# A change to a kernel

A Trainium2 kernel in raw Bass. Each change is traced through the code before it is run; then its result is given, and at the end why.

## The inputs

The reference program's inputs, by name, type and shape:

~~~text
x: float32 [4, 512, 256]
ctx_512: float32 [4, 1601, 128]
L0_attn_Wq: float32 [256, 1024]
L0_attn_Wk: float32 [256, 256]
L0_attn_Wv: float32 [256, 256]
L0_attn_Wconv: float32 [1536, 4]
L0_attn_Wa: float32 [256, 16]
L0_attn_Walpha: float32 [256, 16]
L0_attn_Wb: float32 [256, 4]
L0_attn_A_log: float32 [16]
L0_attn_dt_bias: float32 [16]
L0_attn_norm_w: float32 [64]
L0_attn_Wo: float32 [1024, 256]
L0_xattn_Wq: float32 [256, 256]
L0_xattn_bq: float32 [256]
L0_xattn_Wk: float32 [128, 256]
L0_xattn_bk: float32 [256]
L0_xattn_Wv: float32 [128, 256]
L0_xattn_bv: float32 [256]
L0_ffn_Wr: float32 [8, 256]
L0_ffn_br: float32 [8]
L0_ffn_W1: float32 [8, 1024, 256]
L0_ffn_b1: float32 [8, 1024]
L0_ffn_W2: float32 [8, 256, 1024]
L0_ffn_b2: float32 [8, 256]
L0_ffn_gamma: float32 [256]
L0_ffn_beta: float32 [256]
L1_attn_Wqkv: float32 [768, 256]
L1_attn_bqkv: float32 [768]
L1_attn_Wproj: float32 [256, 256]
L1_attn_bproj: float32 [256]
L1_attn_qn_w: float32 [16]
L1_attn_kn_w: float32 [16]
L1_xattn_Wk: float32 [256, 256]
L1_xattn_bk: float32 [256]
L1_xattn_Wq: float32 [256, 256]
L1_xattn_bq: float32 [256]
L1_xattn_Wv: float32 [256, 256]
L1_xattn_bv: float32 [256]
L1_xattn_Wck: float32 [128, 256]
L1_xattn_bck: float32 [256]
L1_xattn_Wcq: float32 [256, 256]
L1_xattn_bcq: float32 [256]
L1_xattn_Wcv: float32 [128, 256]
L1_xattn_bcv: float32 [256]
L1_xattn_Wp: float32 [256, 256]
L1_xattn_bp: float32 [256]
L1_ffn_W_in: float32 [256, 1024]
L1_ffn_b_in: float32 [1024]
L1_ffn_W_out: float32 [1024, 256]
L1_ffn_b_out: float32 [256]
~~~

## The kernel

This version passes the check below. Parts that the changes do not touch are left out, as marked.

~~~python
from contextlib import ExitStack
import numpy as np
import concourse.bass as bass
from concourse import mybir
F32 = mybir.dt.float32
BF16 = mybir.dt.bfloat16
ALU = mybir.AluOpType
ACT = mybir.ActivationFunctionType
AX = mybir.AxisListType.X
RMAX = bass.bass_isa.ReduceOp.max
P = 128
B, T, D = 4, 512, 256
TT = T // P
NT = B * TT
KD = D // P
LN_EPS = 1e-5
EPS = 1e-6
EXP_LN = "natural_log_exp_and_others"
NEG = -1e30
PRIMED = 1
# ... lines 21 to 27 stand in the diff
CLAST = LC - (CT - 1) * P
H, HD, SH = 16, 16, 32
NG = 4
SW = 4 * SH
E, F = 8, 1024
FT = F // P
class Chain:
    def __init__(self, eng, sem, per):
        self.eng, self.sem, self.per, self.n, self.k = eng, sem, per, 0, 0
    def begin(self, n):
        self.n, self.k = n, 0
    def done(self, ins):
        ins.then_inc(self.sem, 1)
        self.k += 1
    def wait(self):
        self.eng.wait_ge(self.sem, self.n * self.per + self.k)
    def link(self, ins):
        self.done(ins)
        self.wait()
    def end(self):
        assert self.k == self.per, (self.sem, self.k)
class Core:
    pass
def bc(ap, shape):
    return ap.to_broadcast(shape)
def tools(nc, ctx, stage):
    def sb(name, shape, dt=F32):
        return ctx.enter_context(nc.sbuf_tensor(f"{stage}_{name}", shape, dt))
    def ps(name, shape, dt=F32):
        return ctx.enter_context(nc.psum_tensor(f"{stage}_{name}", shape, dt))
    def sem(name):
        return nc.alloc_semaphore(f"{stage}_{name}")
    return sb, ps, sem
def constants(nc, k, x_in, ctx):
    sb, ps, sem = tools(nc, ctx, "c")
# ... lines 63 to 67 left out
    k.tri = sb("tri", [P, P])
# ... lines 69 to 93 left out
class Norm:
    def __init__(self, nc, k, sb, sem):
# ... lines 96 to 102 left out
        self.xT = sb("ln_xT", [P, KD, T])
        self.s_bn, self.s_mv, self.s_ln, self.s_rstd = (sem(f"ln_{x}") for x in ("bn", "mv", "log", "rstd"))
        self.s_xn, self.s_turned, self.s_xT = (sem(f"ln_{x}") for x in ("xn", "turned", "xT"))
# ... lines 106 to 112 left out
    def rstd_of(self, act, n):
        act.wait_ge(self.s_mv, n * TT + TT)
        act.activation(self.lnv[:], self.mv[:, :, 1], ACT.Ln, bias=self.k.ln_eps[:]).then_inc(self.s_ln, 1)
        act.wait_ge(self.s_ln, n + 1)
        act.activation(self.rstd[:], self.lnv[:], ACT.Exp, scale=-0.5).then_inc(self.s_rstd, 1)
    def scale(self, dve, b, n):
# ... lines 119 to 128 left out
    def keep(self, dve, n, two_banks):
        dve.wait_ge(self.s_turned, n * TT * KD + TT * KD)
        dve.tensor_copy(self.xT[:], two_banks[:]).then_inc(self.s_xT, 1)
class WholeNorm:
    def __init__(self, k, sb, sem, xn, xT, banks):
        self.k, self.xn, self.xT, self.banks = k, xn, xT, banks
        self.st, self.mv = sb("ln_st", [P, NT, 6]), sb("ln_mv", [P, NT, 2])
        self.lnv, self.rstd_, self.spare = sb("ln_lnv", [P, NT]), sb("ln_rstd", [P, NT]), sb("ln_spare", [P, 1])
        self.s_bn, self.s_mv, self.s_ln, self.s_rstd, self.s_xn, self.s_turned, self.s_xT = (
            sem(f"ln_{x}") for x in ("bn", "mv", "log", "rstd", "xn", "turned", "xT"))
# ... lines 139 to 144 left out
    def rstd(self, act):
        act.wait_ge(self.s_mv, NT)
        act.activation(self.lnv[:], self.mv[:, :, 1], ACT.Ln, bias=self.k.ln_eps[:]).then_inc(self.s_ln, 1)
        act.wait_ge(self.s_ln, 1)
        act.activation(self.rstd_[:], self.lnv[:], ACT.Exp, scale=-0.5).then_inc(self.s_rstd, 1)
    def scale(self, dve):
# ... lines 151 to 165 left out
    def keep(self, dve, b):
        dve.wait_ge(self.s_turned, b + 1)
        dve.tensor_copy(self.xT[:, :, b * T:(b + 1) * T], self.two_banks(b)).then_inc(self.s_xT, 1)
def gated_attention(nc, k, d):
    ctx = ExitStack()
# ... lines 171 to 190 stand in the diff
        X0 = sb("X0", [P, TT, 2, P])
        X1 = sb("X1", [P, TT, 2, P])
        Xs = sb("Xs", [P, TT, 2, P])
        kT = sb("kT", [P, T])
        vT = sb("vT", [HK, T])
        sq = sb("sq", [P, G4 * TT * HK])
        ssk, lnk, nk, nke, rk = (sb(x, [P, TT]) for x in ("ssk", "lnk", "nk", "nke", "rk"))
        KKV = sb("KKV", [P, TT, 3 * HK])
# ... lines 199 to 201 left out
        KVw = sb("KVw", [P, TT - 1, 2, 2, 2 * HK])
        Hs = sb("Hs", [P, TT - 1, 2, 2 * HK])
        Hb = sb("Hb", [P, TT - 1, 2, 2, 2, HK])
        Wm = sb("Wm", [P, 2, 2, 2, 2, P])
        o = sb("o", [P, TT, G4, HK])
        on = sb("on", [P, TT, G4, HK])
# ... lines 208 to 214 stand in the diff
        s_silu, s_kvt, s_ssk, s_nk, s_kn, s_v, s_kT, s_kTc = (
            sem(x) for x in ("silu", "kvt", "ssk", "nk", "kn", "v", "kT", "kTc"))
        s_KVw, s_st, s_H, s_W, s_Wm, s_Y, s_X, s_Xs = (
            sem(x) for x in ("KVw", "st", "H", "W", "Wm", "Y", "X", "Xs"))
# ... lines 219 to 224 stand in the diff
        vps = bank[:, 5, 0:TT * HK].rearrange("p (c f) -> p c f", c=TT)
        Eps = bank[:, 6:8, :].rearrange("p a (c i t) -> p (a c) i t", c=2, i=2)
        st = bank[:, 6:8, :].rearrange("p a (c i f) -> p (a c) i f", c=2, i=2)
# ... lines 228 to 230 left out
            return bank[:, 4 + cc, :].rearrange("p (c i t) -> p c i t", c=2, i=2)
        O = bank[:, 6:8, :].rearrange("p a (c i q f) -> p (a c) i q f", c=2, i=2, q=2)
        with nc.Block() as block:
# ... lines 234 to 253 stand in the diff
                        M = P if m < 3 else HK
                        for h in range(KD):
                            mm = pe.matmul(bank[0:M, m, :], w[:, h, m * P:m * P + M], ln.xT[:, h, :],
# ... lines 257 to 285 stand in the diff
                        for q in range(2):
                            pe.matmul(bank[:, 2 * cc + q, :], k.identb[:],
                                      bc(k.mask_kq[:].unsqueeze(1), [P, 4, P]), start=True, stop=False)
                            for c in range(2):
                                for i in range(2):
                                    mm = pe.matmul(pair(cc)[:, q, c, i, :],
                                                   bc(g[:, 2 * cc + c, 2 * i + q:2 * i + q + 1], [P, P]),
                                                   k.tri[:], start=False, stop=c == 1 and i == 1)
                        mm.then_inc(s_D, 1)
                    pe.wait_ge(s_kn, n + 1)
                    for c in range(TT):
                        pe.transpose(kps[:, c, :], KKV[:, c, 0:P], k.ident[:]).then_inc(s_kT, 1)
                    pe.wait_ge(s_Ee, n + 1)
                    for c in range(TT - 1):
                        pe.wait_ge(s_KVw, n * (TT - 1) + c + 1)
                        for q in range(2):
                            mm = pe.matmul(st[q * HK:(q + 1) * HK, c], KKV[:, c, 0:HK],
# ... lines 303 to 306 left out
                    for r in range(3):
# ... lines 308 to 316 left out
                        for cc in range(2):
# ... lines 318 to 323 left out
                            for c in range(2 * cc, 2 * cc + 2):
# ... lines 325 to 334 left out
                                else:
                                    for i in range(2):
# ... lines 337 to 341 left out
                                        for q in range(2):
                                            mm = pe.matmul(O[:, c, i, q], Wm[:, cc, q, c % 2, i, :],
                                                           KKV[:, c, P:], start=c == 0, stop=True,
                                                           skip_group_check=True)
                            mm.then_inc(s_Y if r < 2 else s_O, 1)
                def out(n):
                    pe.wait_ge(s_on, n + 1)
                    for h in range(2):
                        for c in range(TT):
                            pe.transpose(bank[:, 4 + h, c * P:(c + 1) * P],
                                         on[:, c, 2 * h:2 * h + 2, :].rearrange("p a f -> p (a f)"),
                                         k.ident[:]).then_inc(s_oT, 1)
                    pe.wait_ge(s_oTc, n + 1)
                    pe.wait_ge(s_wos, n + 1 + PRIMED)
                    for c in range(TT):
                        for h in range(2):
                            mm = pe.matmul(bank[:, 6 + c // 2, (c % 2) * D:(c % 2 + 1) * D], oT[:, h, c, :],
                                           wos[:, h, :], start=h == 0, stop=h == 1)
                    mm.then_inc(s_out, 1)
                with pe.Fori(0, B) as b:
# ... lines 362 to 367 stand in the diff
                        attend(n)
                        project(n + 1)
                        out(n)
                    attend(b * HKV + (HKV - 1))
                    out(b * HKV + (HKV - 1))
            @block.vector
            def _(dve):
# ... lines 375 to 396 stand in the diff
                                cv[0:M, m, lag:], ALU.mult, ALU.add)
                        if lag == KW - 1:
# ... lines 399 to 426 stand in the diff
                    own.link(dve.reciprocal(rk[:], nke[:]))
                    dve.tensor_tensor(KKV[:, :, 0:P], kps, bc(rk[:].unsqueeze(2), [P, TT, P]), ALU.mult)\
                       .then_inc(s_kn, 1)
                    dve.wait_ge(s_G, n + 1)
                    dve.tensor_scalar(negG[:].rearrange("p c h -> p (c h)"), bank[:, 3, 0:TT * G4], -1.0, None,
                                      ALU.mult).then_inc(s_Gc, 1)
                    dve.wait_ge(s_wo, n * 16 + 16)
                    dve.tensor_scalar(wos[:], wo[:], normw[:], None, ALU.mult).then_inc(s_wos, 1)
                    dve.wait_ge(s_kn, n + 1)
                    dve.wait_ge(s_v, n + 1)
                    for c in range(TT - 1):
                        if c % 2 == 0:
                            dve.wait_ge(s_De, n * 2 + c // 2 + 1)
                        for q in range(2):
                            ins = dve.tensor_tensor(
                                KVw[:, c, q], bc(KKV[:, c, HK:].unsqueeze(1), [P, 2, P]),
                                bc(Dm[:, c // 2, q, c % 2, :, P - 1:P], [P, 2, P]), ALU.mult)
                        ins.then_inc(s_KVw, 1)
                    dve.wait_ge(s_silu, n * 4 + 4)
# ... lines 446 to 450 left out
                    for c in range(1, TT - 1):
                        for i in range(2):
                            ins = dve.scalar_tensor_tensor(Hs[:, c, i, :], Hs[:, c - 1, i, :],
                                                           Ed[:, c, i, P - 1:P], st[:, c, i, :],
                                                           ALU.mult, ALU.add)
                        ins.then_inc(s_H, 1)
                        if c < TT - 2:
                            dve.wait_ge(s_H, n * 3 + c + 1)
                    for r in range(3):
# ... lines 460 to 462 left out
                        for cc in range(2 if r < 2 else 0):
                            dve.wait_ge(s_Y, n * 4 + 2 * r + cc + 1)
                            dve.scalar_tensor_tensor(
                                X1[:, 2 * cc:2 * cc + 2].rearrange("p c i t -> p (c i t)"), bank[:, 4 + cc, :],
                                -DAMP, X0[:, 2 * cc:2 * cc + 2].rearrange("p c i t -> p (c i t)"),
                                ALU.mult, ALU.add).then_inc(s_X, 1)
                            dve.wait_ge(s_X, n * 4 + 2 * r + cc + 1)
                            lo = max(1, 2 * cc)
                            dve.tensor_tensor(Xs[:, lo:2 * cc + 2], X1[:, lo:2 * cc + 2], Ed[:, lo:2 * cc + 2],
# ... lines 472 to 521 stand in the diff
                        if m < 2:
                            act.activation(X0[:, :, m, :], cv[:, m, :].rearrange("p (c t) -> p c t", c=TT),
                                           ACT.Silu).then_inc(s_silu, 1)
                        else:
                            M, to = (P, kT) if m == 2 else (HK, vT)
                            act.activation(to[:], cv[0:M, m, :], ACT.Silu).then_inc(s_silu, 1)
# ... lines 528 to 538 stand in the diff
                                             accum_out=ssk[:, c:c + 1])
                    own.link(ins)
                    own.link(act.activation(lnk[:], ssk[:], ACT.Ln, bias=k.tiny[:]))
                    act.activation(nk[:], lnk[:], ACT.Exp, scale=0.5).then_inc(s_nk, 1)
                    act.wait_ge(s_E, n * 8 + 8)
                    act.activation(Ed[:].rearrange("p c i t -> p (c i t)"),
                                   bank[:, 6:8, :].rearrange("p a n -> p (a n)"), ACT.Exp).then_inc(s_Ee, 1)
                    act.wait_ge(s_Gc, n + 1)
                    for cc in range(2):
                        act.wait_ge(s_D, n * 2 + cc + 1)
                        for q in range(2):
                            for c in range(2):
                                for i in range(2):
                                    h = 2 * i + q
                                    ins = act.activation(Dm[:, cc, q, c, i, :], pair(cc)[:, q, c, i, :], ACT.Exp,
                                                         bias=negG[:, 2 * cc + c, h:h + 1])
                        ins.then_inc(s_De, 1)
                    act.wait_ge(s_kT, n * 4 + 4)
                    for q in range(2):
                        part = slice(q * HK, (q + 1) * HK)
                        ins = act.activation(kTn[part, q], kps[part], ACT.Copy)
                    ins.then_inc(s_kTc, 1)
                    for c in range(TT - 1):
                        act.wait_ge(s_H, n * 3 + c + 1)
                        for q in range(2):
                            part = slice(q * HK, (q + 1) * HK)
                            ins = act.activation(Hb[part, c, :, :, q, :],
                                                 Hs[part, c].rearrange("p i (a f) -> p i a f", a=2), ACT.Copy)
                        ins.then_inc(s_Hb, 1)
                def out(n):
                    act.wait_ge(s_o, n + 1)
                    act.activation(sq[:], o[:].rearrange("p c h f -> p (c h f)"), ACT.Square).then_inc(s_sq, 1)
                    act.wait_ge(s_ss, n + 1)
                    own.link(act.activation(lno[:], sso[:], ACT.Ln, bias=k.eps[:], scale=1.0 / HK))
# ... lines 573 to 579 stand in the diff
                        attend(n)
                        out(n)
                        silus(n + 1)
                    attend(b * HKV + (HKV - 1))
                    out(b * HKV + (HKV - 1))
def context_attention(nc, k, d):
    ctx = ExitStack()
    with ctx:
        sb, ps, sem = tools(nc, ctx, "ca")
        ln = Norm(nc, k, sb, sem)
        wq = sb("wq", [P, KD, D])
        wk, wv = sb("wk", [P, D]), sb("wv", [P, D])
# ... lines 592 to 601 left out
        bank = ps("bank", [P, 8, 512])
        s_w, s_c = sem("w"), sem("c")
        s_kp, s_k, s_qp, s_q, s_vp, s_v = (sem(x) for x in ("kp", "k", "qp", "q", "vp", "v"))
        s_S, s_m, s_e, s_tp, s_t, s_o, s_r, s_x = (sem(x) for x in ("S", "m", "e", "tp", "t", "o", "r", "x"))
# ... lines 606 to 609 left out
        with nc.Block() as block:
            @block.sync
            def _(sp):
# ... lines 613 to 616 left out
                sp.dma_start(wv[:], d["ca_wv"]).then_inc(s_w, 16)
# ... lines 618 to 622 left out
            def _(pe):
                pe.sem_inc(s_vp, PRIMED)
                pe.wait_ge(s_w, 6 * 16)
                with pe.Fori(0, B) as b:
# ... lines 627 to 663 left out
                    for t in range(TT):
# ... lines 665 to 669 left out
                        for g, (at, count) in enumerate(groups):
                            if t or g >= 2:
                                pe.wait_ge(s_t, (b * TT + t) * 4 + g - 1)
# ... lines 673 to 678 left out
                        for g, (at, count) in enumerate(groups):
                            pe.wait_ge(s_t, (b * TT + t) * 4 + g + 1)
# ... lines 681 to 686 left out
                        mm.then_inc(s_o, 1)
            @block.vector
            def _(dve):
                dve.sem_inc(s_x, PRIMED)
                dve.wait_ge(s_w, 6 * 16)
                with dve.Fori(0, B) as b:
# ... lines 693 to 695 left out
                    for g in range(VG):
                        dve.wait_ge(s_vp, b * VG + g + 1 + PRIMED)
                        if g < VG - 1:
                            dve.tensor_tensor(V[:, 2 * g:2 * g + 2, :],
                                              bank[:, vbank[g % 4], :].rearrange("p (a n) -> p a n", a=2),
                                              bc(bv[:].unsqueeze(1), [P, 2, D]), ALU.add).then_inc(s_v, 1)
                        else:
                            dve.tensor_tensor(V[0:CLAST, 2 * g, :], bank[0:CLAST, vbank[g % 4], 0:D], bv[0:CLAST],
                                              ALU.add).then_inc(s_v, 1)
# ... lines 705 to 709 left out
                    for t in range(TT):
                        if t + 1 < TT:
                            top(t + 1)
                        for g in (0, 2):
                            at, count = groups[g]
                            dve.wait_ge(s_tp, (b * TT + t) * 4 + g + 1)
                            if g == 2:
                                dve.wait_ge(s_t, (b * TT + t) * 4 + 2)
                            dve.tensor_copy(PT[:, at:at + count, :],
                                            bank[:, 4, :].rearrange("p (a n) -> p a n", a=4)).then_inc(s_t, 1)
                        dve.wait_ge(s_e, b * TT + t + 1)
                        dve.reciprocal(rinv[:, t:t + 1], rsum[:, t:t + 1]).then_inc(s_r, 1)
                        dve.wait_ge(s_r, b * TT + t + 1)
                        dve.wait_ge(s_o, b * TT + t + 1)
                        dve.scalar_tensor_tensor(k.x[:, b * TT + t, :], bank[:, 6, 0:D], rinv[:, t:t + 1],
                                                 k.x[:, b * TT + t, :], ALU.mult, ALU.add).then_inc(s_x, 1)
                    dve.wait_ge(s_x, b * TT + TT + PRIMED)
            @block.scalar
            def _(act):
                act.preload_act_table_set(EXP_LN)
                act.wait_ge(s_w, 6 * 16)
                with act.Fori(0, B) as b:
                    for h in range(KD):
                        act.wait_ge(s_kp, b * 2 + h + 1)
                        act.activation(kT[:, h, :], bank[:, 0:4, :].rearrange("p a n -> p (a n)")[:, 0:LC],
                                       ACT.Identity, bias=bk[:, h:h + 1]).then_inc(s_k, 1)
                    ln.rstd_of(act, b)
                    for h in range(KD):
                        act.wait_ge(s_qp, b * 2 + h + 1)
                        act.activation(qT[:, h, :], bank[:, 4 + h, :], ACT.Identity,
                                       bias=bq[:, h:h + 1]).then_inc(s_q, 1)
                    def exps(t):
# ... lines 742 to 744 left out
                        act.activation(Pr[:], bank[:, 0:4, :].rearrange("p a n -> p (a n)")[:, 0:LC], ACT.Exp,
                                       bias=nm[:, t:t + 1], accum_out=rsum[:, t:t + 1]).then_inc(s_e, 1)
                    exps(0)
                    for t in range(TT):
                        for g in (1, 3):
# ... lines 750 to 752 left out
                            act.wait_ge(s_t, (b * TT + t) * 4 + g)
                            act.activation(PT[0:kn, at:at + count, :],
                                           bank[0:kn, 5, 0:count * P].rearrange("p (a n) -> p a n", n=P),
                                           ACT.Copy).then_inc(s_t, 1)
                        if t + 1 < TT:
                            exps(t + 1)
def experts(nc, k, d):
    ctx = ExitStack()
    with ctx:
        sb, ps, sem = tools(nc, ctx, "ex")
        xT = sb("xT", [P, KD, NT * P])
# ... lines 764 to 785 left out
        bank = ps("bank", [P, 8, 512])
        ln = WholeNorm(k, sb, sem, acc, xT, bank[:, 4:8, :])
        s_w = sem("w")
# ... lines 789 to 792 left out
        s_h, s_hr, s_o, s_acc = sem("h"), sem("hr"), sem("o"), sem("acc")
        s_gmv, s_gln, s_grs = sem("gmv"), sem("gln"), sem("grs")
        c_dve = sem("c_dve")
        with nc.Block() as block:
# ... lines 797 to 863 left out
            def _(dve):
# ... lines 865 to 876 left out
                for t in range(NT):
                    ins = dve.max(top[:, t, :], lg[:, t, :])
                own.link(ins)
                for t in range(NT):
                    ins = dve.max_index(idx[:, t, :], top[:, t, :], lg[:, t, :])
# ... lines 882 to 914 left out
                for t in range(NT):
                    ins = dve.bn_stats(gst[:, t, :], acc[:, t, :])
                own.link(ins)
                for t in range(NT):
                    ins = dve.bn_aggr(gmv[:, t, :], gst[:, t, :])
                ins.then_inc(s_gmv, 1)
                dve.wait_ge(s_gmv, 1)
                for t in range(NT):
                    ins = dve.scalar_tensor_tensor(acc[:, t, :], acc[:, t, :], gmv[:, t, 0:1], gamma[:],
# ... lines 924 to 927 left out
                for t in range(NT):
                    ins = dve.scalar_tensor_tensor(k.x[:, t, :], acc[:, t, :], grs[:, t:t + 1], k.x[:, t, :],
# ... lines 930 to 933 left out
            def _(act):
# ... lines 935 to 940 left out
                with act.Fori(0, E // 2) as e2:
                    for par in range(2):
                        for b in range(B):
                                u = b % 2
                                n = e2 * (2 * B) + par * B + b
                                for f in range(FT):
                                    act.wait_ge(s_h, n * FT + f + 1)
                                    act.activation(hT[u][:, f, :], bank[:, f % 4, :], ACT.Relu,
                                                   bias=b1[par][:, f:f + 1])\
# ... lines 950 to 969 left out
        for at, count in ((0, 3), (3, 2), (5, 1)):
# ... lines 971 to 1031 left out
class Attention:
# ... lines 1033 to 1036 left out
        self.k, self.bank, self.prep = k, bank, prep
# ... lines 1038 to 1064 left out
        at, N = c.kind.chunks[chunk]
# ... lines 1066 to 1069 left out
        t, h, chunk, at, N = self.maximum_of(c, j)
# ... lines 1071 to 1073 left out
        mm = pe.matmul(dst[:, 0:N], c.kind.q[c.u][0:Heads.ROWS, h, t * P:(t + 1) * P],
                       c.kind.k[c.u][0:Heads.ROWS, h, at:at + N], start=True, stop=True)
# ... lines 1076 to 1092 left out
        at, kn = c.kind.tiles[kt]
# ... lines 1094 to 1132 left out
    def pe_batch(self, pe, b, s0, batch):
# ... lines 1134 to 1136 left out
        for i, c in enumerate(batch.calls):
            following = batch.calls[i + 1] if i + 1 < self.NC else None
# ... lines 1139 to 1241 left out
    def sp_load(self, sp, b, i, ahead=False, fresh=False):
        c = self.calls[i]
        for before in self.calls:
# ... lines 1245 to 1252 left out
        self.k, self.bank, self.yT = k, bank, yT
        self.w, self.bias = sb(f"{name}_w", [P, KD, D]), sb(f"{name}_b", [P, D])
        self.s_w, self.s_t, self.s_c, self.s_p, self.s_b, self.s_x = (
            sem(f"{name}_{x}") for x in ("w", "t", "c", "p", "b", "x"))
# ... lines 1257 to 1289 left out
        self.ln = Norm(nc, k, sb, sem)
        self.w, self.bias = sb("w", [P, KD, 3 * D]), sb("bias", [P, 3 * D])
# ... lines 1292 to 1297 left out
        self.s_w, self.s_ss, self.s_lg, self.s_rs, self.s_pool, self.s_values = (
            sem(x) for x in ("w", "ss", "lg", "rs", "pool", "values"))
# ... lines 1300 to 1311 left out
        ln = self.ln
# ... lines 1313 to 1380 left out
        for half in range(KD):
# ... lines 1382 to 1404 left out
        sb, ps, sem = tools(nc, ctx, "sa")
        bank = ps("bank", [P, 8, 512])
# ... lines 1407 to 1410 left out
        at = Attention(k, sb, sem, bank, [(heads, g) for g in range(NG)], prep, prep_at)
# ... lines 1412 to 1487 left out
        self.k, self.own, self.con = k, own, con
        self.ln = Norm(nc, k, sb, sem)
# ... lines 1490 to 1498 left out
        self.s_w, self.s_c, self.s_split, self.s_values = (sem(x) for x in ("w", "c", "split", "values"))
# ... lines 1500 to 1514 left out
        ln, w, wc, cT = self.ln, self.w, self.wc, self.cT
        what, half, a = self.step(u)
# ... lines 1517 to 1544 left out
        what, half, a = self.step(u)
# ... lines 1546 to 1576 left out
        for half in range(KD):
# ... lines 1578 to 1614 left out
def cross_attention(nc, k, d):
    ctx = ExitStack()
    with ctx:
        sb, ps, sem = tools(nc, ctx, "xa")
        bank = ps("bank", [P, 8, 512])
        own = Heads(nc, sb, sem, "own", T, True)
# ... lines 1621 to 1625 left out
        at = Attention(k, sb, sem, bank, calls, prep, prep_at)
# ... lines 1627 to 1629 left out
        with nc.Block() as block:
# ... lines 1631 to 1678 left out
            def _(dve):
                dve.sem_inc(pr.s_x, PRIMED)
# ... lines 1681 to 1684 left out
                def batch(b, order):
                    at.dve_batch(dve, b, at.before(b), order)
                    dve.wait_ge(at.side_free, at.before(b) + order.sides)
                    dve.tensor_tensor(own.y[:], own.y[:], con.y[:], ALU.add).then_inc(s_y, 1)
# ... lines 1689 to 1693 left out
            def _(act):
                act.sem_inc(prep.s_values, PRIMED)
# ... lines 1696 to 1705 left out
def quantized_ffn(nc, k, d):
    ROUND = 1.5 * 2.0 ** 23
    ctx = ExitStack()
    with ctx:
        sb, ps, sem = tools(nc, ctx, "qf")
# ... lines 1711 to 1713 left out
        wo = sb("wo", [P, FT, D])
# ... lines 1715 to 1724 left out
        bank = ps("bank", [P, 8, 512])
        xn = hT[:].rearrange("p b f t -> p (b f t)")[:, 0:NT * D].rearrange("p (t n) -> p t n", n=D)
        ln = WholeNorm(k, sb, sem, xn, xq, bank[:, 4:8, :])
        s_w, s_wi, s_keep, s_wt, s_wtc = sem("w"), sem("wi"), sem("keep"), sem("wt"), sem("wtc")
        s_xm, s_xa, s_xq, s_is, s_h, s_g, s_hm, s_hm1, s_ha, s_hq, s_o, s_x = (
            sem(x) for x in ("xm", "xa", "xq", "is", "h", "g", "hm", "hm1", "ha", "hq", "o", "x"))
        c_dve = sem("c_dve")
        with nc.Block() as block:
            @block.sync
            def _(sp):
                sp.dma_start(wi[:], d["qf_wi"].rearrange("(f p) n -> p f n", p=P)).then_inc(s_wi, 16)
                sp.dma_start(wo[:], d["qf_wo"].rearrange("(f p) n -> p f n", p=P)).then_inc(s_w, 16)
# ... lines 1737 to 1750 left out
            def _(pe):
# ... lines 1752 to 1761 left out
                for b in range(B):
                    pe.wait_ge(s_xq, b + 1)
                    for f in range(FT):
                        i = b * FT + f
                        if i >= 4:
                            pe.wait_ge(s_g, i - 3)
# ... lines 1768 to 1771 left out
                for t in range(NT):
# ... lines 1773 to 1778 left out
                    mm.then_inc(s_o, 1)
            @block.vector
            def _(dve):
                own = Chain(dve, c_dve, 64)
                own.begin(0)
                def weight(w, a):
                    own.link(dve.reduce_max(am[:, a], w[:], axis=AX, apply_absolute_value=True))
                    scales(own, dve, am[:, a], cl[:, a], rc[:, a], sc[:, a], isc[:, a], 127.0)
                    for f in range(FT):
                        ins = dve.tensor_scalar(w[:, f, :], w[:, f, :], sc[:, a, f:f + 1], ROUND, ALU.mult, ALU.add)
# ... lines 1789 to 1812 left out
                for f in range(FT):
                    ins = dve.tensor_scalar(wo[:, f, :], wo[:, f, :], isc[:, 1, f:f + 1], None, ALU.mult)
                own.link(ins)
                for i in range(B * FT):
                    dve.wait_ge(s_g, i + 1)
# ... lines 1818 to 1826 left out
                def output(t):
                    dve.wait_ge(s_o, t + 1)
                    dve.tensor_tensor(k.x[:, t, :], bank[:, t % 8, 0:D], k.x[:, t, :], ALU.add).then_inc(s_x, 1)
# ... lines 1830 to 1842 left out
            def _(act):
# ... lines 1844 to 1850 left out
                for b in range(B):
                    for f in range(FT):
                        i = b * FT + f
                        act.wait_ge(s_h, i + 1)
                        act.activation(hT[:, b, f, :], bank[:, 4 + i % 4, :], ACT.Gelu, bias=bi[:, f:f + 1],
                                       scale=isf[:, f:f + 1]).then_inc(s_g, 1)
# ... lines 1857 to 1874 left out
def layout(i):
    f = {n: np.asarray(a) for n, a in i.items()}
    d = {"x": f["x"]}
# ... lines 1878 to 1893 stand in the diff
    d["ca_wq"], d["ca_wk"], d["ca_wv"] = (f[f"L0_xattn_W{x}"] for x in "qkv")
    d["ca_bq"], d["ca_bk"] = (f[f"L0_xattn_b{x}"].reshape(KD, P).T for x in "qk")
    d["ca_bv"] = np.tile(f["L0_xattn_bv"], (P, 1))
    d["ex_wr"] = f["L0_ffn_Wr"].T.reshape(KD, P, E).transpose(1, 0, 2)
    d["ex_br"] = np.tile(f["L0_ffn_br"], (P, 1))
    d["ex_b2"] = f["L0_ffn_b2"]
    d["ex_b1"] = f["L0_ffn_b1"].reshape(E, FT, P).transpose(0, 2, 1)
    d["ex_gamma"], d["ex_beta"] = (np.tile(f[f"L0_ffn_{x}"], (P, 1)) for x in ("gamma", "beta"))
# ... lines 1902 to 1904 left out
    d["sa_b"] = np.tile(f["L1_attn_bqkv"], (P, 1))
    d["sa_nw"] = np.tile(np.concatenate([np.tile(f["L1_attn_qn_w"], H), np.tile(f["L1_attn_kn_w"], H)]), (P, 1))
    d["sa_wp"] = f["L1_attn_Wproj"].T
    d["sa_bp"] = np.tile(f["L1_attn_bproj"], (P, 1))
    x = {n: f[f"L1_xattn_{n}"] for n in ("Wq", "bq", "Wk", "bk", "Wv", "bv", "Wcq", "bcq", "Wck", "bck", "Wcv", "bcv")}
    d["xa_w"] = np.concatenate([x["Wq"], x["Wk"], x["Wcq"], x["Wv"]], 1)
# ... lines 1911 to 1932 left out
~~~

## The check

Each version is built for the chip and then run in the instruction-level simulator with its race detector on. The run must end, and the outputs must be finite and agree with the reference within bounds. A version can fail by a data race, a semaphore race, a deadlock, NaN or inf, wrong values, a read of memory that it has not written, or a refusal by the build. The simulator fills memory that was never written with NaN and refuses most reads of bytes that still belong to an earlier tile. The race detector takes semaphore waits and drains, with what follows from them, as order. Queue order serves between TensorE's matmuls and transposes, except in the row-tile case below; on another engine it does not order a compute instruction's write after an earlier compute instruction's read, whatever the distance. It also counts as data races, when nothing orders them, two engines on one PSUM bank and 32-partition quadrant, reads included; two matmuls from different row tiles of one tiling mode into one bank and quadrant; and two Pool instructions in which different Q7 cores both read or both write the same 16 partitions, the cores being counted from each operand's start partition. A wait on an engine's compute instruction covers its earlier compute instructions. Most reads of SBUF or PSUM bytes last written under another tensor's name are refused, padding included.

## Change 1, to the kernel above

~~~diff
--- before.py
+++ after.py
@@ -21,7 +21,7 @@
 HQ, HKV, HK, KW = 16, 4, 64, 4
 G4 = HQ // HKV
 CW = G4 * HK + 3 * HK
-SMALL = 2 * G4 + 1
+SMALL = 2 * HQ + HKV
 DAMP = 0.25
 LC, CD = 1601, 128
 CT = -(-LC // P)
@@ -171,20 +171,22 @@
     with ctx:
         sb, ps, sem = tools(nc, ctx, "ga")
         ln = Norm(nc, k, sb, sem)
-        w = sb("w", [P, KD, CW + SMALL])
+        w = sb("w", [P, KD, CW])
+        wsm = sb("wsm", [P, KD, SMALL])
         taps = sb("taps", [P, 4, KW])
-        rows = sb("rows", [P, 2 * G4])
+        rows = sb("rows", [P, 2 * HQ])
         wo = sb("wo", [P, 2, D])
         wos = sb("wos", [P, 2, D])
         normw = sb("normw", [P, 1])
         cv = sb("cv", [P, 4, T])
         small = sb("small", [P, TT, SMALL])
-        z, az, e1, l1, sp_ = (sb(x, [P, TT, G4]) for x in ("z", "az", "e1", "l1", "sp"))
-        ea = sb("ea", [P, G4])
-        eab = sb("eab", [P, TT, G4 + 1])
-        den = sb("den", [P, TT, G4 + 1])
-        gates = sb("gates", [P, TT, G4 + 1])
-        alpha = sb("alpha", [P, TT, G4])
+        z, az, e1, l1, sp_ = (sb(x, [P, TT, HQ]) for x in ("z", "az", "e1", "l1", "sp"))
+        ea = sb("ea", [P, HQ])
+        eab = sb("eab", [P, TT, HQ + HKV])
+        den = sb("den", [P, TT, HQ + HKV])
+        gates = sb("gates", [P, TT, HQ + HKV])
+        alpha = sb("alpha", [P, TT, HQ])
+        gall = sb("gall", [P, TT, HQ])
         g = sb("g", [P, TT, G4])
         gd = sb("gd", [P, TT, G4, HK])
         negG = sb("negG", [P, TT, G4])
@@ -208,7 +210,7 @@
         sso, lno, ro = (sb(x, [P, TT * G4]) for x in ("sso", "lno", "ro"))
         oT = sb("oT", [P, 2, TT, P])
         bank = ps("bank", [P, 8, 512])
-        s_w, s_t, s_r, s_wo, s_nw = (sem(x) for x in ("w", "taps", "rows", "wo", "normw"))
+        s_w, s_t, s_wo, s_nw = (sem(x) for x in ("w", "taps", "wo", "normw"))
         s_proj, s_small, s_conv, s_smallc, s_az, s_es, s_l1 = (
             sem(x) for x in ("proj", "small", "conv", "smallc", "az", "es", "l1"))
         s_g, s_G, s_Gc, s_E, s_Ee, s_D, s_De = (sem(x) for x in ("g", "G", "Gc", "E", "Ee", "D", "De"))
@@ -219,6 +221,7 @@
         s_O, s_o, s_sq, s_ss, s_ro, s_on, s_oT, s_oTc, s_out, s_x = (
             sem(x) for x in ("O", "o", "sq", "ss", "ro", "on", "oT", "oTc", "out", "x"))
         s_Hb, s_zero, s_lag = sem("Hb"), sem("zero"), sem("lag")
+        c_gate, c_act_gate = sem("c_gate"), sem("c_act_gate")
         s_gd, s_wos, c_dve, c_act = sem("gd"), sem("wos"), sem("c_dve"), sem("c_act")
         turned = bank[:, 6:8, :]
         kps = bank[:, 4, :].rearrange("p (c f) -> p c f", c=TT)
@@ -234,20 +237,21 @@
             @block.sync
             def _(sp):
                 sp.dma_start(normw[:], d["ga_normw"]).then_inc(s_nw, 16)
+                sp.dma_start(rows[:], d["ga_rows"]).then_inc(s_nw, 16)
+                sp.dma_start(wsm[:], d["ga_small"].rearrange("(h p) n -> p h n", p=P)).then_inc(s_nw, 16)
                 with sp.Fori(0, B) as b:
                     with sp.Fori(0, HKV) as j:
                         n = b * HKV + j
-                        sp.wait_ge(s_small, n + PRIMED)
+                        sp.wait_ge(s_proj, n * 4 + PRIMED)
                         sp.dma_start(w[:], d["ga_w"][j].rearrange("(h p) n -> p h n", p=P)).then_inc(s_w, 16)
                         sp.wait_ge(s_conv, n * 4 + PRIMED)
                         sp.dma_start(taps[:], d["ga_taps"][j]).then_inc(s_t, 16)
-                        sp.wait_ge(s_g, n + PRIMED)
-                        sp.dma_start(rows[:], d["ga_rows"][j]).then_inc(s_r, 16)
                         sp.wait_ge(s_wos, n + PRIMED)
                         sp.dma_start(wo[:], d["ga_wo"][j].rearrange("(h p) n -> p h n", p=P)).then_inc(s_wo, 16)
             @block.tensor
             def _(pe):
-                pe.sem_inc(s_small, PRIMED)
+                pe.sem_inc(s_proj, PRIMED)
+                pe.wait_ge(s_nw, 48)
                 def project(n):
                     pe.wait_ge(s_w, n * 16 + 16)
                     for m in (2, 3, 0, 1):
@@ -257,29 +261,23 @@
                                            start=h == 0, stop=h == KD - 1)
                         mm.then_inc(s_proj, 1)
                 def attend(n):
-                    for t in range(TT):
-                        for h in range(KD):
-                            mm = pe.matmul(bank[:, 4, t * 16:t * 16 + SMALL], ln.xT[:, h, t * P:(t + 1) * P],
-                                           w[:, h, CW:], start=h == 0, stop=h == KD - 1)
-                    mm.then_inc(s_small, 1)
+                    pe.wait_ge(s_smallc, b + 1)
                     pe.wait_ge(s_silu, n * 4 + 2)
-                    pe.wait_ge(s_smallc, n + 1)
                     for c in range(TT):
                         pe.transpose(kps[:, c, :], kT[:, c * P:(c + 1) * P], k.ident[:]).then_inc(s_kvt, 1)
                     for c in range(TT):
                         pe.transpose(vps[:, c, :], vT[:, c * P:(c + 1) * P], k.ident[0:HK, 0:HK])\
                           .then_inc(s_kvt, 1)
-                    pe.wait_ge(s_g, n + 1 + PRIMED)
-                    pe.wait_ge(s_silu, n * 4 + 4)
-                    pe.wait_ge(s_conv, n * 4 + 4 + PRIMED)
-                    pe.matmul(bank[:, 3, 0:TT * G4], k.tri[:], g[:].rearrange("p c h -> p (c h)"),
-                              start=True, stop=True).then_inc(s_G, 1)
                     pe.wait_ge(s_gd, n + 1)
                     pe.wait_ge(s_x, n + PRIMED)
                     for c in range(TT):
                         for i in range(2):
                             pe.matmul(Eps[:, c, i, :], gd[:, c, 2 * i:2 * i + 2, :].rearrange("p a f -> p (a f)"),
                                       k.tri[:], start=True, stop=True).then_inc(s_E, 1)
+                    pe.wait_ge(s_silu, n * 4 + 4)
+                    pe.wait_ge(s_conv, n * 4 + 4 + PRIMED)
+                    pe.matmul(bank[:, 3, 0:TT * G4], k.tri[:], g[:].rearrange("p c h -> p (c h)"),
+                              start=True, stop=True).then_inc(s_G, 1)
                     for cc in range(2):
                         if cc == 1:
                             pe.wait_ge(s_Gc, n + 1)
@@ -362,6 +360,11 @@
                     pe.wait_ge(s_x, b * HKV + PRIMED)
                     ln.turn(pe, b, turned)
                     pe.wait_ge(ln.s_xT, b + 1)
+                    for t in range(TT):
+                        for h in range(KD):
+                            mm = pe.matmul(bank[:, 4, t * SMALL:(t + 1) * SMALL], ln.xT[:, h, t * P:(t + 1) * P],
+                                           wsm[:, h, :], start=h == 0, stop=h == KD - 1)
+                    mm.then_inc(s_small, 1)
                     project(b * HKV)
                     with pe.Fori(0, HKV - 1) as j:
                         n = b * HKV + j
@@ -375,22 +378,21 @@
                 dve.memset(kTn[:], 0.0).then_inc(s_zero, 1)
                 dve.memset(Hb[:], 0.0).then_inc(s_zero, 1)
                 dve.sem_inc(s_conv, PRIMED)
-                dve.sem_inc(s_g, PRIMED)
                 dve.sem_inc(s_wos, PRIMED)
                 dve.sem_inc(s_x, PRIMED)
-                own = Chain(dve, c_dve, 6)
-                dve.wait_ge(s_nw, 16)
-                def convolve(n, lag):
-                    if lag == 0:
+                own, gate_steps = Chain(dve, c_dve, 2), Chain(dve, c_gate, 4)
+                dve.wait_ge(s_nw, 48)
+                def convolve(n, lag, half):
+                    if lag == 0 and half == 0:
                         dve.wait_ge(s_t, n * 16 + 16)
-                    else:
-                        dve.wait_ge(s_lag, n * (KW - 1) + lag)
-                    for at, m in enumerate((2, 3, 0, 1)):
+                    if lag:
+                        dve.wait_ge(s_lag, n * (2 * (KW - 1)) + half * (KW - 1) + lag)
+                    for a, m in enumerate(((2, 3), (0, 1))[half]):
                         M = P if m < 3 else HK
                         if lag == 0:
-                            dve.wait_ge(s_proj, n * 4 + at + 1)
-                            ins = dve.tensor_scalar(cv[0:M, m, :], bank[0:M, m, :], taps[0:M, m, KW - 1:KW], None,
-                                                    ALU.mult)
+                            dve.wait_ge(s_proj, n * 4 + 2 * half + a + 1 + PRIMED)
+                            ins = dve.tensor_scalar(cv[0:M, m, :], bank[0:M, m, :], taps[0:M, m, KW - 1:KW],
+                                                    None, ALU.mult)
                         else:
                             ins = dve.scalar_tensor_tensor(
                                 cv[0:M, m, lag:], bank[0:M, m, 0:T - lag], taps[0:M, m, KW - 1 - lag:KW - lag],
@@ -399,28 +401,33 @@
                             ins.then_inc(s_conv, 1)
                     if lag < KW - 1:
                         ins.then_inc(s_lag, 1)
-                def attend(n):
+                def gates_of(b):
+                    gate_steps.begin(b)
+                    dve.wait_ge(s_small, b + 1)
+                    dve.tensor_copy(small[:], bank[:, 4, 0:TT * SMALL].rearrange("p (t s) -> p t s", t=TT))\
+                       .then_inc(s_smallc, 1)
+                    dve.wait_ge(s_smallc, b + 1)
+                    gate_steps.link(dve.tensor_tensor(z[:], small[:, :, 0:HQ],
+                                                      bc(rows[:, HQ:].unsqueeze(1), [P, TT, HQ]), ALU.add))
+                    dve.scalar_tensor_tensor(az[:], z[:], -1.0, z[:], ALU.mult, ALU.max).then_inc(s_az, 1)
+                    dve.wait_ge(s_es, b + 1)
+                    gate_steps.link(dve.tensor_scalar(den[:], eab[:], 1.0, None, ALU.add))
+                    gate_steps.link(dve.reciprocal(gates[:], den[:]))
+                    dve.tensor_scalar(alpha[:], gates[:, :, 0:HQ], HK ** -0.5, None, ALU.mult)
+                    dve.wait_ge(s_l1, b + 1)
+                    gate_steps.link(dve.scalar_tensor_tensor(sp_[:], z[:], 0.0, l1[:], ALU.max, ALU.add))
+                    dve.scalar_tensor_tensor(gall[:], sp_[:], -1.0, bc(ea[:].unsqueeze(1), [P, TT, HQ]),
+                                             ALU.mult, ALU.mult).then_inc(s_g, 1)
+                    dve.wait_ge(s_g, b + 1)
+                    gate_steps.end()
+                def group_gates(j):
+                    dve.tensor_copy(g[:], gall[:, :, bass.ds(j * G4, G4)])
+                    dve.tensor_copy(gd[:], bc(gall[:, :, bass.ds(j * G4, G4)].unsqueeze(3), [P, TT, G4, HK]))\
+                       .then_inc(s_gd, 1)
+                def attend(n, j):
                     own.begin(n)
-                    dve.wait_ge(s_small, n + 1 + PRIMED)
-                    dve.tensor_copy(small[:], bank[:, 4, 0:TT * 16].rearrange("p (t s) -> p t s", t=TT)
-                                    [:, :, 0:SMALL]).then_inc(s_smallc, 1)
-                    dve.wait_ge(s_smallc, n + 1)
-                    dve.wait_ge(s_r, n * 16 + 16)
-                    own.link(dve.tensor_tensor(z[:], small[:, :, 0:G4],
-                                               bc(rows[:, G4:].unsqueeze(1), [P, TT, G4]), ALU.add))
-                    dve.scalar_tensor_tensor(az[:], z[:], -1.0, z[:], ALU.mult, ALU.max).then_inc(s_az, 1)
-                    dve.wait_ge(s_es, n + 1)
-                    own.link(dve.tensor_scalar(den[:], eab[:], 1.0, None, ALU.add))
-                    own.link(dve.reciprocal(gates[:], den[:]))
-                    dve.tensor_scalar(alpha[:], gates[:, :, 0:G4], HK ** -0.5, None, ALU.mult)
-                    dve.wait_ge(s_l1, n + 1)
-                    own.link(dve.scalar_tensor_tensor(sp_[:], z[:], 0.0, l1[:], ALU.max, ALU.add))
-                    dve.scalar_tensor_tensor(g[:], sp_[:], -1.0, bc(ea[:].unsqueeze(1), [P, TT, G4]),
-                                             ALU.mult, ALU.mult).then_inc(s_g, 1)
-                    dve.wait_ge(s_g, n + 1 + PRIMED)
-                    dve.tensor_copy(gd[:], bc(g[:].unsqueeze(3), [P, TT, G4, HK])).then_inc(s_gd, 1)
                     dve.wait_ge(s_kvt, n * 8 + 8)
-                    dve.tensor_tensor(KKV[:, :, P:], vps, bc(gates[:, :, G4:], [P, TT, HK]), ALU.mult)\
+                    dve.tensor_tensor(KKV[:, :, P:], vps, bc(gates[:, :, bass.ds(j + HQ, 1)], [P, TT, HK]), ALU.mult)\
                        .then_inc(s_v, 1)
                     dve.wait_ge(s_nk, n + 1)
                     own.link(dve.tensor_scalar(nke[:], nk[:], EPS, None, ALU.add))
@@ -472,50 +479,67 @@
                                               ALU.mult).then_inc(s_Xs, 1)
                     dve.wait_ge(s_O, n * 2 + 2)
                     own.end()
-                def out(n, following):
-                    dve.tensor_tensor(o[:].rearrange("p c h f -> p (c h) f"),
-                                      O.rearrange("p c i q f -> p (c i q) f"),
-                                      bc(alpha[:].rearrange("p c h -> p (c h)").unsqueeze(2),
-                                         [P, TT * G4, HK]), ALU.mult).then_inc(s_o, 1)
-                    if following is not None:
-                        convolve(following, 0)
+                def out(n, j, following):
+                    dve.tensor_tensor(o[:], O.rearrange("p c i q f -> p c (i q) f"),
+                                      bc(alpha[:, :, bass.ds(j * G4, G4)].unsqueeze(3), [P, TT, G4, HK]),
+                                      ALU.mult).then_inc(s_o, 1)
+                    if following:
+                        group_gates(j + 1)
                     dve.wait_ge(s_sq, n + 1)
                     dve.reduce_sum(sso[:], sq[:].rearrange("p (a f) -> p a f", f=HK), axis=AX).then_inc(s_ss, 1)
-                    if following is not None:
-                        convolve(following, 1)
+                    if following:
+                        convolve(n + 1, 0, 0)
                     dve.wait_ge(s_ro, n + 1)
                     dve.tensor_tensor(on[:].rearrange("p c h f -> p (c h) f"),
                                       o[:].rearrange("p c h f -> p (c h) f"),
                                       bc(ro[:].unsqueeze(2), [P, TT * G4, HK]), ALU.mult).then_inc(s_on, 1)
-                    if following is not None:
-                        convolve(following, 2)
+                    if following:
+                        convolve(n + 1, 1, 0)
+                        convolve(n + 1, 2, 0)
                     dve.wait_ge(s_oT, n * 8 + 8)
                     dve.tensor_copy(oT[:], bank[:, 4:6, :].rearrange("p h (c t) -> p h c t", c=TT))\
                        .then_inc(s_oTc, 1)
-                    if following is not None:
-                        convolve(following, 3)
+                    if following:
+                        convolve(n + 1, 3, 0)
+                        convolve(n + 1, 0, 1)
+                        convolve(n + 1, 1, 1)
                     dve.wait_ge(s_out, n + 1)
                     xb = k.x[:, bass.ds(b * TT, TT), :].rearrange("p t n -> p (t n)")
                     dve.tensor_tensor(xb, bank[:, 6:8, :].rearrange("p a n -> p (a n)"), xb,
                                       ALU.add).then_inc(s_x, 1)
+                    if following:
+                        convolve(n + 1, 2, 1)
+                        convolve(n + 1, 3, 1)
                     dve.wait_ge(s_x, n + 1 + PRIMED)
                 with dve.Fori(0, B) as b:
                     dve.wait_ge(s_x, b * HKV + PRIMED)
                     ln.stats(dve, b, b)
                     ln.scale(dve, b, b)
                     ln.keep(dve, b, turned)
-                    for lag in range(KW):
-                        convolve(b * HKV, lag)
+                    gates_of(b)
+                    group_gates(0)
+                    for half in range(2):
+                        for lag in range(KW):
+                            convolve(b * HKV, lag, half)
                     with dve.Fori(0, HKV - 1) as j:
                         n = b * HKV + j
-                        attend(n)
-                        out(n, n + 1)
-                    attend(b * HKV + (HKV - 1))
-                    out(b * HKV + (HKV - 1), None)
+                        attend(n, j)
+                        out(n, j, True)
+                    attend(b * HKV + (HKV - 1), HKV - 1)
+                    out(b * HKV + (HKV - 1), HKV - 1, False)
             @block.scalar
             def _(act):
-                own = Chain(act, c_act, 4)
+                own, gate_steps = Chain(act, c_act, 3), Chain(act, c_act_gate, 1)
                 act.wait_ge(s_zero, 2)
+                act.wait_ge(s_nw, 48)
+                def gates_of(b):
+                    gate_steps.begin(b)
+                    act.wait_ge(s_az, b + 1)
+                    gate_steps.link(act.activation(e1[:], az[:], ACT.Exp, scale=-1.0))
+                    act.activation(ea[:], rows[:, 0:HQ], ACT.Exp)
+                    act.activation(eab[:], small[:, :, HQ:], ACT.Exp, scale=-1.0).then_inc(s_es, 1)
+                    act.activation(l1[:], e1[:], ACT.Ln, bias=1.0).then_inc(s_l1, 1)
+                    gate_steps.end()
                 def silus(n):
                     for at, m in enumerate((2, 3, 0, 1)):
                         act.wait_ge(s_conv, n * 4 + at + 1 + PRIMED)
@@ -528,11 +552,6 @@
                 def attend(n):
                     own.begin(n)
                     act.preload_act_table_set(EXP_LN)
-                    act.wait_ge(s_az, n + 1)
-                    own.link(act.activation(e1[:], az[:], ACT.Exp, scale=-1.0))
-                    act.activation(ea[:], rows[:, 0:G4], ACT.Exp)
-                    act.activation(eab[:], small[:, :, G4:], ACT.Exp, scale=-1.0).then_inc(s_es, 1)
-                    act.activation(l1[:], e1[:], ACT.Ln, bias=1.0).then_inc(s_l1, 1)
                     act.wait_ge(s_kvt, n * 8 + 4)
                     for c in range(TT):
                         ins = act.activation(sq[:, c * HK:(c + 1) * HK], kps[:, c, 0:HK], ACT.Square,
@@ -573,7 +592,9 @@
                     act.activation(ro[:], lno[:], ACT.Exp, scale=-0.5).then_inc(s_ro, 1)
                     own.end()
                 with act.Fori(0, B) as b:
+                    act.preload_act_table_set(EXP_LN)
                     ln.rstd_of(act, b)
+                    gates_of(b)
                     silus(b * HKV)
                     with act.Fori(0, HKV - 1) as j:
                         n = b * HKV + j
@@ -1878,16 +1899,14 @@
     wq, wk, wv = f["L0_attn_Wq"], f["L0_attn_Wk"], f["L0_attn_Wv"]
     d["ga_w"] = np.stack([np.concatenate(
         [wq[:, 256 * j:256 * j + 256], wk[:, 64 * j:64 * j + 64], wk[:, 64 * j:64 * j + 64],
-         wv[:, 64 * j:64 * j + 64], f["L0_attn_Wa"][:, 4 * j:4 * j + 4], f["L0_attn_Walpha"][:, 4 * j:4 * j + 4],
-         f["L0_attn_Wb"][:, j:j + 1]], 1) for j in range(HKV)])
+         wv[:, 64 * j:64 * j + 64]], 1) for j in range(HKV)])
+    d["ga_small"] = np.concatenate([f["L0_attn_Wa"], f["L0_attn_Walpha"], f["L0_attn_Wb"]], 1)
     c = f["L0_attn_Wconv"]
     d["ga_taps"] = np.stack([np.stack(
         [c[256 * j:256 * j + 128], c[256 * j + 128:256 * j + 256],
          np.concatenate([c[1024 + 64 * j:1088 + 64 * j]] * 2), np.concatenate([c[1280 + 64 * j:1344 + 64 * j]] * 2)],
         1) for j in range(HKV)])
-    d["ga_rows"] = np.stack([np.tile(np.concatenate(
-        [f["L0_attn_A_log"][4 * j:4 * j + 4], f["L0_attn_dt_bias"][4 * j:4 * j + 4]])[None], (P, 1))
-        for j in range(HKV)])
+    d["ga_rows"] = np.tile(np.concatenate([f["L0_attn_A_log"], f["L0_attn_dt_bias"]]), (P, 1))
     d["ga_wo"] = f["L0_attn_Wo"].reshape(HKV, 256, D)
     d["ga_normw"] = np.tile(f["L0_attn_norm_w"], 2)[:, None]
     d["ctxT"] = f["ctx_512"].transpose(0, 2, 1)
~~~

### Trace

1. The hunks in order.
 - `SMALL` goes from 9 to 36.
 - `w` loses the small columns. `wsm`, a wider `rows`, wider gate buffers and `gall` appear.
 - `s_r` goes; `c_gate` and `c_act_gate` come.
 - Sync: `rows` and `wsm` load once on `s_nw`. The `w` load waits on `s_proj`.
 - PE: `s_proj` is primed, and the small matmuls move to batch level in bank 4. The `s_G` matmul into bank 3 moves after the Eps matmuls into banks 6 and 7.
 - DVE: `convolve` is split into halves. `gates_of(b)` runs per batch and `group_gates` per group. Slices use `bass.ds(j...)`.
 - ACT: `gates_of(b)` runs per batch, and `attend` loses four activations.
 - `layout`: `ga_small` is new, and `ga_rows` is flat.

2. Shapes.
 - `SMALL` = 2*16+4 = 36, and four token tiles take 144 fp32 of bank 4's 512.
 - `small[:, :, HQ:]` has 20 columns, equal to the HQ+HKV of `eab`, `den` and `gates`.
 - The columns of `ga_small` are Wa (16), Walpha (16), Wb (4). So z is 0:16, alpha is gates 0:16, and beta of group j is gates 16+j, which `bass.ds(j + HQ, 1)` selects.
 - Group j formerly took heads 4j..4j+3; `bass.ds(j * G4, G4)` takes the same.
 - `ga_rows` is [128, 32], A_log then dt_bias, matching `rows[:, 0:HQ]` and `rows[:, HQ:]`.
 - Growth is about 3 KB per partition, small enough to skip the sum.

3. First loads. Three DMAs share `s_nw`, and every consumer (PE, DVE, ACT) waits for 48, the full sum. No intermediate value is used, so the Trainium skill's DMA warning about two in-flight DMAs sharing a semaphore does not bite. PE primes `s_proj` before this wait, so sync is not held either.

4. Can `w` be overwritten while it is read? Sync at n=0 waits for 1, the priming. At n=1 it waits for 5, which is 1 plus four projection increments. At n=15 it waits for 61. The only readers of `w` are now the projections, and the small columns come from `wsm`. DVE waits `n * 4 + 2 * half + a + 1 + PRIMED`: 2, 3, 4, 5 for n=0 in PE's order 2, 3, 0, 1. The counts agree.

5. `s_lag`: one increment for each of lags 0, 1, 2 in each half gives six per n.
 - Half 0 waits 6n+1, 6n+2, 6n+3; half 1 waits 6n+4, 6n+5, 6n+6.
 - At half 1, lag 1 the increments so far are three from half 0 plus one, giving 6n+4.
 - Each increment sits on the half's second instruction and covers the first.
 - `s_conv` still rises in the order 2, 3, 0, 1, matching `silus`. The `taps` load waits for all four of n-1.
 - Overwriting `cv` for n+1 needs ACT's reads for n to be done; `dve.wait_ge(s_silu, n * 4 + 4)` in `attend` stands before `out`.

6. Bank 4. The small matmuls of batch b follow `pe.wait_ge(s_x, b * HKV + PRIMED)`, after DVE has read `oT` from banks 4 and 5. DVE copies after `s_small` b+1, and the first kps transpose waits `s_smallc` b+1. For groups 1 to 3 that wait is already met, so what protects the bank? PE's `out(n)` waits `s_oTc` n+1 before `attend(n + 1)`, so DVE's last read of banks 4 and 5 is complete. ACT's kps reads lie behind the `s_ro`, `s_on` chain that leads to that point.

7. The moved G matmul. It reads `g`, whose `s_g` wait went. `group_gates` writes `g` just before `gd`, and `gd` carries `s_gd`; PE waits `s_gd` n+1, which covers the earlier copy. Bank 3 still waits for `s_conv` n*4+4+PRIMED and `s_silu`, both above the D matmuls of `cc == 0`. The Eps matmuls keep `s_x` n+PRIMED for banks 6 and 7.

8. Is `g` or `gd` rewritten too early? `group_gates(j + 1)` follows `dve.wait_ge(s_O, n * 2 + 2)`. O matmuls come after every Eps, G and D matmul of n in PE order, so all reads are covered. `s_gd` receives one increment from `group_gates(0)` and three from the loop, four per batch: n+1 fits at b=0 and also at b=1, n=4.

9. Gate chain on DVE: links on z, `den`, `gates` and `sp_` make 4, as `Chain(dve, c_gate, 4)` asks.
 - `alpha` has no increment, but the later `sp_` link covers it before `out` reads it.
 - `gall` is closed by `dve.wait_ge(s_g, b + 1)` before `group_gates(0)`.
 - Next-batch writes of `gall`, `gates` and `alpha` come after DVE's own wait on `s_x`, which covers the last reads.
 - `own` keeps `nke` and `rk`: 2.

10. Gate chain on ACT: one link on `e1` orders the Ln. `ea` precedes `eab`, which carries `s_es`. Rewriting `eab`, `ea` and `l1` in batch b+1 follows `s_az` b+2, behind DVE's earlier reads. `own` keeps the `ssk`, `lnk` and `lno` links: 3. The `s_az` wait removed from `attend` also used to order the `sq` rewrite; `act.wait_ge(s_ss, n + 1)` in `out` already puts DVE's read of `sq` first.

11. Deadlock in the steady state. DVE `out(n)` waits in `convolve(n + 1, 0, 0)` for two projections of n+1. PE issues `project(n + 1)` before `out(n)`, needing only `w` of n+1. Sync released that load on project n, after passing its iteration-n `s_wos` wait, met by DVE's group n-1. ACT reaches `silus(n + 1)` after `s_ro`, and DVE needs no silu until `attend(n + 1)`. At batch start DVE needs ACT's `s_es` and `s_l1`, which ACT reaches after `rstd_of` with only `s_az` required. PE in `attend` waits `s_silu` n*4+4 after Eps, and DVE finishes the last two convolutions without needing PE. No cycle appears.

12. Operands. The `out` product now has three free dimensions: O with steps 256, 64, 1 and alpha with steps 16, 1, 0. The Trainium skill describes tensor-tensor patterns as 3-D and carries partitions separately, so three free dimensions fit. Only O is in PSUM, and all start partitions are 0. Dynamic `bass.ds` on a loop value is already used for `k.x`; here it indexes the free dimension.

13. Banks during overlap. DVE reads banks 2 and 3 then 0 and 1 for n+1 while PE uses 4 to 7 in `out(n)`, and then 4 to 7 at the head of `attend(n + 1)`. DVE reads bank 2 only after its projection; PE is then on bank 3. No bank is shared by two engines.

14. The semaphore count rises by one net. The total over all stages cannot be formed from the printed lines and leaves a small risk of a refusal. The riskiest new access is G's read of `g` without its own increment, closed by `pe.wait_ge(s_gd, n + 1)`; next is the rewrite of `gd`, closed by the `s_O` wait. No fault was found, so the expectation is that the version passes.

Verdict before the run: it passes the check (chance of passing: 84 in 100).

### Result

The version passed the check.

## Why change 1 passed

A near version deadlocked:

~~~text
DeadlockException: Deadlock detected!
simulate(): machine quiescent with 24 timeline(s) still parked — deadlock:
  core 0 I-1145: parked on SemWait { wait: SyncWait { sync_type: semaphore, id: 116, ant_name: Some("ga_conv"), wait_mode: sem_ge_reg, wait_value: None, wait_reg: Some("Activation_tmp_1142") }, receive_overhead_ns: 8 }
  core 0 I-1350: parked on SemWait { wait: SyncWait { sync_type: semaphore, id: 96, ant_name: Some("barrier_Pool_Activation_PE_DVE_SP_gather"), wait_mode: sem_ge_imm, wait_value: Some(4), wait_reg: None }, receive_overhead_ns: 8 }
[cut]
~~~

From that version to this one (the hunks that bear on the fault; 5 others are left out):

~~~diff
--- before.py
+++ after.py
@@ -383,24 +383,23 @@
                 own, gate_steps = Chain(dve, c_dve, 2), Chain(dve, c_gate, 4)
                 dve.wait_ge(s_nw, 48)
-                def convolve(n, lag, halves):
-                    for half in halves:
-                        if lag == 0 and half == 0:
-                            dve.wait_ge(s_t, n * 16 + 16)
-                        if lag:
-                            dve.wait_ge(s_lag, n * (2 * (KW - 1)) + half * (KW - 1) + lag)
-                        for a, m in enumerate(((2, 3), (0, 1))[half]):
-                            M = P if m < 3 else HK
-                            if lag == 0:
-                                dve.wait_ge(s_proj, n * 4 + 2 * half + a + 1 + PRIMED)
-                                ins = dve.tensor_scalar(cv[0:M, m, :], bank[0:M, m, :], taps[0:M, m, KW - 1:KW],
-                                                        None, ALU.mult)
-                            else:
-                                ins = dve.scalar_tensor_tensor(
-                                    cv[0:M, m, lag:], bank[0:M, m, 0:T - lag], taps[0:M, m, KW - 1 - lag:KW - lag],
-                                    cv[0:M, m, lag:], ALU.mult, ALU.add)
-                            if lag == KW - 1:
-                                ins.then_inc(s_conv, 1)
-                        if lag < KW - 1:
-                            ins.then_inc(s_lag, 1)
+                def convolve(n, lag, half):
+                    if lag == 0 and half == 0:
+                        dve.wait_ge(s_t, n * 16 + 16)
+                    if lag:
+                        dve.wait_ge(s_lag, n * (2 * (KW - 1)) + half * (KW - 1) + lag)
+                    for a, m in enumerate(((2, 3), (0, 1))[half]):
+                        M = P if m < 3 else HK
+                        if lag == 0:
+                            dve.wait_ge(s_proj, n * 4 + 2 * half + a + 1 + PRIMED)
+                            ins = dve.tensor_scalar(cv[0:M, m, :], bank[0:M, m, :], taps[0:M, m, KW - 1:KW],
+                                                    None, ALU.mult)
+                        else:
+                            ins = dve.scalar_tensor_tensor(
+                                cv[0:M, m, lag:], bank[0:M, m, 0:T - lag], taps[0:M, m, KW - 1 - lag:KW - lag],
+                                cv[0:M, m, lag:], ALU.mult, ALU.add)
+                        if lag == KW - 1:
+                            ins.then_inc(s_conv, 1)
+                    if lag < KW - 1:
+                        ins.then_inc(s_lag, 1)
                 def gates_of(b):
                     gate_steps.begin(b)
@@ -520,6 +519,7 @@
                     gates_of(b)
                     group_gates(0)
-                    for lag in range(KW):
-                        convolve(b * HKV, lag, (0, 1))
+                    for half in range(2):
+                        for lag in range(KW):
+                            convolve(b * HKV, lag, half)
                     with dve.Fori(0, HKV - 1) as j:
                         n = b * HKV + j
~~~

It could most easily have broken on `s_lag`, one counter shared by both halves. The rule is in the code: `dve.wait_ge(s_lag, n * (2 * (KW - 1)) + half * (KW - 1) + lag)` expects all three increments of half 0 before any of half 1. At n=0 the passing order, `for half in range(2):` outside `for lag in range(KW):`, gives 1, 2, 3 from half 0 and a fourth from half 1 at lag 0. Its wait for 4 at lag 1 is then met. In `out` the calls also finish half 0 before half 1.

The near version ran `convolve(b * HKV, lag, (0, 1))` with lag outside. Lag 0 gave 2 and lag 1 of half 0 gave 3, yet half 1 at lag 1 waited for 4. Only later instructions on the same queue could supply it, so DVE stops before any `s_conv` increment after the priming. The message shows a wait on `ga_conv` whose register is named for Activation, which fits `silus` waiting for the first convolution. The DVE wait is likely in the cut part. The five hunks left out are not needed to explain the hang: the counts in the printed lines already stop DVE in the first batch.

The trace in hindsight. The forecast was right. Step 5 decided it: it counted the increments in issue order and found "three from half 0 plus one, giving 6n+4", exactly the count the near version lacked. Step 11 closed the waits between engines.



Step 14 left the semaphore total open because lines are left out, and step 2 skipped the space sum; the result settles both for the build. It also settles, for the checker, the doubts over `g` read under `s_gd` and over the operand with three free dimensions in step 12. A run on a chip: not run.

To carry over. When one semaphore counts steps of two interleavable sequences, list its increments in the engine's issue order at every call site, the first-trip one included, and compare each wait value with the count reached before it.
